# A change to a kernel

A Trainium2 kernel in raw Bass. Each change is traced through the code before it is run; then its result is given, and at the end why.

## The inputs

From the reference program:

~~~python
kernel_name = 'mk_prb_d1_jaxref_r8_3e673c'
~~~

The reference program's inputs, by name, type and shape:

~~~text
L0_attn_x: float32 [8, 512, 128]
L0_attn_ln_g: float32 [128]
L0_attn_ln_b: float32 [128]
L0_attn_combine_w: float32 [128, 256]
L0_attn_combine_b: float32 [128]
L0_attn_f_in_w: float32 [512, 128]
L0_attn_f_conv_w: float32 [256, 4]
L0_attn_f_conv_b: float32 [256]
L0_attn_f_x_w: float32 [40, 256]
L0_attn_f_dt_w: float32 [256, 8]
L0_attn_f_dt_b: float32 [256]
L0_attn_f_A_log: float32 [256, 16]
L0_attn_f_D: float32 [256]
L0_attn_f_out_w: float32 [128, 256]
L0_attn_b_in_w: float32 [512, 128]
L0_attn_b_conv_w: float32 [256, 4]
L0_attn_b_conv_b: float32 [256]
L0_attn_b_x_w: float32 [40, 256]
L0_attn_b_dt_w: float32 [256, 8]
L0_attn_b_dt_b: float32 [256]
L0_attn_b_A_log: float32 [256, 16]
L0_attn_b_D: float32 [256]
L0_attn_b_out_w: float32 [128, 256]
L0_ffn_router_w: float32 [8, 128]
L0_ffn_gate_w: float32 [8, 352, 128]
L0_ffn_up_w: float32 [8, 352, 128]
L0_ffn_down_w: float32 [8, 128, 352]
~~~

## The kernel

This version passes the check below. Parts that the changes do not touch are left out, as marked.

~~~python
import concourse.bass as bass
from concourse import mybir
from contextlib import ExitStack
F32 = mybir.dt.float32
I32 = mybir.dt.int32
U32 = mybir.dt.uint32
ALU = mybir.AluOpType
ACT = mybir.ActivationFunctionType
AX_X = mybir.AxisListType.X
P = 128
NB, L, H = 8, 512, 128
KB = L // P
NBLK = NB * KB
DI, DS, DR, NTAP = 256, 16, 8, 4
NDBC = DR + 2 * DS
G, DD = 4, 32
R = DS // G
J = DI // DD
RH = 2
NSTEP = J * R // RH
UNITS = 2 * NB
E, IF, IFP = 8, 352, 384
NCH = IFP // P
NTILE = NBLK + E - 1
# ... lines 25 to 57 stand in the diff
    return [b for b in range(NB) if gather_step(b) + k == m]
def late_step(b):
    return NSTEP * (2 * b + 2) + (7 if b < NB - 1 else 1)
# ... lines 61 to 69 stand in the diff
    return m + 1 - sum(x <= m for x in C_ON_DVE)
def c_on_dve(m):
    return sum(x <= m for x in C_ON_DVE)
def mamba_moe_kernel(nc, x, in_wT, conv_wT, x_wT, dt_wT, A_log, out_w, comb_wT, comb_b,
                     col_vectors, router_wT, gate_up, down, consts, out):
    ctx = ExitStack()
    with ctx:
        def sb(name, shape, dt=F32):
            return ctx.enter_context(nc.sbuf_tensor(name, shape, dt))
        def sem(name):
            return ctx.enter_context(nc.semaphore(name))
        def sems(name, n):
            return [sem(f"{name}{i}") for i in range(n)]
        def dram(name, shape, dt=F32):
            return nc.dram_tensor(name, shape, dt, kind="Internal").ap()
        xn_d = dram("xn_scratch", (NBLK * P, H))
        base_d = dram("base_scratch", (NBLK * P, H))
        attn_d = dram("attn_scratch", (NBLK * P, H))
        sorted_d = dram("sorted_tokens", (NTILE * P, H))
        ffn_d = dram("sorted_ffn", (NTILE * P, H))
        dbc_d = dram("dbc_scratch", (2, NDBC, L))
# ... lines 91 to 95 left out
        w_in = sb("w_in", [P, 2, NTAP + 1, DI])
# ... lines 97 to 99 left out
        w_out = sb("w_out", [P, 2, 2, H])
        cols = sb("cols", [P, 16])
        A_sb = sb("A_sb", [P, 2, J, R])
        rw = sb("rw", [P, E])
        comb_bias = sb("comb_bias", [1, H])
        xn = sb("xn", [P, KB, H])
        xn2 = sb("xn2", [P, KB, H])
        stats = sb("stats", [P, KB, 6])
        moments = sb("moments", [P, NB, KB, 2])
# ... lines 109 to 115 stand in the diff
        du = sb("du", [P, 3, L])
        zs = sb("zs", [P, 2, 2, L])
        dbc = sb("dbc", [NDBC, L])
        delta_rep = sb("delta_rep", [P, NP, 2, L])
        B_rep = sb("B_rep", [P, 2, R, L])
        C_rep = sb("C_rep", [P, 2, R, L])
        dA = sb("dA", [P, NA, R * L + 1])
        hs = sb("hs", [P, NH, RH * L])
        yg = sb("yg", [P, 2, 2, L])
        base_in = sb("base_in", [P, KB, H])
        gu_w = sb("gu_w", [P, NW, 2, IFP])
        dn_w = sb("dn_w", [P, ND, NCH, H])
        xs = sb("xs", [P, 2, H])
        xsT = sb("xsT", [P, 2, P])
        th_f = sb("th_f", [P, 3, IFP])
        up_f = sb("up_f", [P, 2, IFP])
        ys = sb("ys", [P, 2, H])
        fin = (sb("fin", [P, KB, H]), xn)
        attn_in = sb("attn_in", [P, 2, KB, H])
        xin = attn_in
        logits = sb("logits", [P, NBLK, E])
        pos_u = sb("pos_u", [P, NBLK], U32)
        ej_i = sb("ej_i", [P, NTILE], I32)
# ... lines 139 to 141 left out
        Y, F, M = bank("y"), bank("front"), bank("moe")
        in_b = ctx.enter_context(nc.psum_tensor("in_b", [P, R + 1, L], F32))
# ... lines 144 to 148 left out
        cwb = C_rep[:, 1, :, :].rearrange("p b c -> p (b c)").rearrange("p (d k c) -> p d k c", d=2, k=NTAP)
        inw_t = B_rep[:, 1, :, :].rearrange("p b c -> p (b c)")[:, 0:2 * 2 * DI].rearrange("p (d c) -> p d c", d=2)
        outw_t = hs[:, 0, 0:2 * DI].rearrange("p (d c) -> p d c", d=2)
        combw_t = hs[:, 1, 0:2 * H].rearrange("p (d o) -> p d o", d=2)
        def conv_bias(d, h):
            return cols[:, 2 * d + h:2 * d + h + 1]
        def dt_bias(d, h):
            return cols[:, 4 + 2 * d + h:5 + 2 * d + h]
        def scratch(i, n=NBLK * E):
            return gu_w[:, i // 3, :, :].rearrange("p a b -> p (a b)")[:, (i % 3) * 256:(i % 3) * 256 + n]
        in_front, in_rest = sem("in_front"), sem("in_rest")
        in_x = sems("in_x", 2)
        out_xn = sem("out_xn")
        out_base = sems("out_base", 2)
        in_again = sem("in_again")
        out_dbc = sem("out_dbc")
        in_bc = sems("in_bc", 2)
        in_pair = sems("in_pair", NP)
        in_base, out_attn = sem("in_base"), sem("out_attn")
        out_clear = sem("out_clear")
        in_sort, out_sort = sems("in_sort", 2), sems("out_sort", 2)
        in_xs = sems("in_xs", 2)
        in_expert, in_down = sems("in_expert", NW), sems("in_down", ND)
        out_ys = sems("out_ys", 2)
        in_gather = sems("in_gather", 2)
        in_attn, out_fin = sems("in_attn", 2), sems("out_fin", 2)
        pe_wout, pe_xn_turned, pe_logits, pe_x_turned = sem("pe_wout"), sem("pe_xn_turned"), sem("pe_logits"), sem("pe_x_turned")
        pe_in, pe_z, pe_dbc, pe_dt = sem("pe_in"), sem("pe_z"), sem("pe_dbc"), sem("pe_dt")
        pe_first, pe_du, pe_y, pe_out = sem("pe_first"), sem("pe_du"), sem("pe_y"), sem("pe_out")
# ... lines 178 to 184 stand in the diff
        dve_const, dve_win, dve_diag, dve_wout = sem("dve_const"), sem("dve_win"), sem("dve_diag"), sem("dve_wout")
        dve_norm, dve_shift = sem("dve_norm"), sem("dve_shift")
        dve_delta, dve_du = sem("dve_delta"), sem("dve_du")
        dve_mult, dve_scan, dve_C, dve_gated = sem("dve_mult"), sem("dve_scan"), sem("dve_C"), sem("dve_gated")
        dve_sum, dve_route = sem("dve_sum"), sem("dve_route")
        dve_late = sem("dve_late")
        pool_zero, pool_rstd, pool_base, pool_fin = sem("pool_zero"), sem("pool_rstd"), sem("pool_base"), sem("pool_fin")
        pool_delta, pool_du, pool_C = sem("pool_delta"), sem("pool_du"), sem("pool_C")
        pool_gated, pool_acted, pool_sum = sem("pool_gated"), sem("pool_acted"), sem("pool_sum")
# ... lines 194 to 205 left out
        def wait_gated(e, i):
            if i < 2 * UNITS - 1:
# ... lines 208 to 221 left out
        def wait_pair(e, q):
            if q == 0:
                e.wait_ge(act_first, 2)
            else:
                e.wait_ge(in_pair[q % NP], 32 * ((q - 1) // NP + 1 if q % NP else q // NP))
        def sync_program(e):
            e.dma_start(xin[:, 0, :, :], by_batch(x, 0)).then_inc(in_x[0], 16)
            e.dma_start(cwb.rearrange("p d k c -> p (d k c)"),
                        conv_wT.unsqueeze(0).broadcast_to([P, 2 * NTAP * DI])).then_inc(in_front, 16)
# ... lines 231 to 242 left out
            def store_dbc(v):
                e.wait_ge(act_dbc, v + 1)
# ... lines 245 to 247 left out
            def load_bc(v):
# ... lines 249 to 252 left out
                if v >= 2:
                    e.wait_ge(dve_mult, NSTEP * (v - 1))
                    wait_c(e, NSTEP * (v - 1) - 1)
                for dst, row in ((B_rep, DR), (C_rep, DR + DS)):
                    e.dma_start(dst[:, k, :, :].rearrange("p r t -> p (r t)"),
                                dbc_d[k, row:row + DS, :].rearrange("(g r) t -> g (r t)", g=G)
                                .unsqueeze(0).broadcast_to([DD, G, R * L])).then_inc(in_bc[k], 16)
            def load_pair(v, p):
# ... lines 261 to 264 left out
                for j in range(2):
                    c = (2 * p + j) % 4 * DD
                    e.dma_start(delta_rep[:, q % NP, j, :], tmpA[c:c + DD, p // 2, :]
                                .unsqueeze(1).broadcast_to([DD, G, L])).then_inc(in_pair[q % NP], 16)
# ... lines 269 to 274 left out
            for n in range(0, NTILE, KB):
                w = min(KB, NTILE - n)
                e.dma_start(flat[:, n:n + w, :],
                            up_f[:, :, :].rearrange("p a c -> p (a c)")[:, 0:w * H].rearrange(
                                "p (n h) -> p n h", h=H)).then_inc(out_clear, 16)
            for m in range(STEPS):
                u, s = divmod(m, NSTEP)
                for c in norms(m, 0):
# ... lines 283 to 288 left out
                for v in fronts(m, -10):
                    store_dbc(v)
                for v in fronts(m, -9):
                    load_bc(v)
                for v in fronts(m, -6):
                    load_pair(v, 0)
                for v in fronts(m, -5):
                    load_pair(v, 1)
                for v in fronts(m, -2):
                    load_pair(v, 2)
                if s == 2 and u < UNITS:
                    load_pair(u, 3)
                for c in norms(m, 2):
                    store_norm(c)
                for c in norms(m, 3):
                    store_base(c)
                if s == NSTEP - 2 and u % 2 == 1:
# ... lines 306 to 310 left out
                for b in range(NB):
                    if out_step(b, 6) == m:
                        wait_sum(e, b)
                        dst = out if b >= NB - LATE else attn_d
                        e.dma_start(by_batch(dst, b), base_in[:, :, :]).then_inc(out_attn, 16)
                for c in range(NB):
                    if R0 + 2 + 2 * c == m:
                        e.wait_ge(out_xn, 16 * (c + 1))
                        if c >= 2:
                            e.wait_ge(out_sort[c % 2], 64 * (c // 2))
# ... lines 321 to 327 stand in the diff
                        e.wait_ge(dve_route, N_TILE_EXPERT)
# ... lines 329 to 345 stand in the diff
                    if b < NB - LATE:
                        e.wait_ge(pool_fin, b + 1)
                        e.dma_start(by_batch(out, b), fin[b % 2][:, :, :]).then_inc(out_fin[b % 2], 16)
                for b in gathers(m, 0):
                    if b < NB - LATE:
                        e.wait_ge(out_attn, 16 * (b + 1))
# ... lines 352 to 359 left out
        def tensor_program(e):
            def turn_xn(c):
                e.wait_ge(act_xn, c + 1)
                if c == 0:
                    e.wait_ge(act_first, 2)
                else:
                    e.wait_ge(act_logits, c)
                for k in range(KB):
                    i = e.transpose(M[:, k * P:(k + 1) * P], xn[:, k, :], ident)
                i.then_inc(pe_xn_turned, 1)
            def router(c):
                e.wait_ge(act_xnT, c + 1)
                for k in range(KB):
                    i = e.matmul(M[:, k * E:(k + 1) * E], xnT[:, k * P:(k + 1) * P], rw[:, :], start=True, stop=True)
                i.then_inc(pe_logits, 1)
            def turn_x(b):
                e.wait_ge(act_xn2, b + 1)
# ... lines 377 to 383 stand in the diff
                    i = e.transpose(F[:, k * P:(k + 1) * P], xn2[:, k, :], ident)
                i.then_inc(pe_x_turned, 1)
            def in_proj(v, h, part):
                b, d = divmod(v, 2)
# ... lines 388 to 417 stand in the diff
                    i = e.matmul(F[0:NDBC, :], w_x[:, d, h, :], xi[:, v % 2, h, :], start=(h == 0), stop=(h == 1))
                i.then_inc(pe_dbc, 1)
            def dt_proj(v, h):
                d = v % 2
                if h:
                    e.wait_ge(act_dt, 2 * v + 1)
                else:
                    e.wait_ge(act_dbc, v + 1)
                e.matmul(F[:, :], w_dt[:, d, h * P:(h + 1) * P], dbc[0:DR, :], start=True, stop=True).then_inc(pe_dt, 1)
# ... lines 427 to 432 left out
            def first_pair():
                wait_delta(e, 0, 0)
                e.wait_ge(act_dt, 2)
                e.wait_ge(dve_wout, 1)
                for j in range(2):
                    e.matmul((F, M)[j][:, :], spread(j), tmpA[:, 0, :], start=True, stop=True).then_inc(pe_first, 1)
            def first_skip():
                e.wait_ge(dve_diag, 1)
                e.matmul(Y[:, :], diag_D[:, :], xi[:, 0, 0, :], start=True, stop=False, skip_group_check=True)
            def sum_states(u, p, rh):
                m = NSTEP * u + 4 * p
# ... lines 444 to 446 left out
                for r in range(RH):
                    for w in range(2):
                        c = (2 * p + w) % 4
                        i = e.matmul(Y[c * DD:(c + 1) * DD, :], sel, hs[:, (m + 2 * w + rh) % NH, r * L:(r + 1) * L],
                                     start=False, stop=(rh == 1 and r == RH - 1), skip_group_check=True)
                if rh:
# ... lines 453 to 459 stand in the diff
                    e.wait_ge(dve_const, 1)
                e.matmul(F[:, :].rearrange("p (k h) -> p k h", k=KB), ones[0:1, :],
                         comb_bias[:, :].unsqueeze(1).broadcast_to([1, KB, H]),
                         start=True, stop=False, skip_group_check=True)
            def out_mm(b, q):
                wait_gated(e, 4 * b + q)
                for k in range(KB):
                    i = e.matmul(F[:, k * H:(k + 1) * H], yg[:, q // 2, q % 2, k * P:(k + 1) * P],
# ... lines 468 to 470 left out
            for d in range(2):
                for h in range(2):
                    i = e.matmul(M[:, (2 * d + h) * H:(2 * d + h + 1) * H], outw_t[:, d, h * P:(h + 1) * P],
                                 combw_t[:, d, :], start=True, stop=True)
            i.then_inc(pe_wout, 1)
            turn_x(0)
            in_proj(0, 0, 0)
# ... lines 478 to 526 stand in the diff
                    for q in range(4):
                        if out_step(b, q) == m:
                            out_mm(b, q)
                if m == R0:
                    e.wait_ge(dve_route, N_PREFIX - 1)
                    e.matmul(M[:, 0:256], tri, scratch(0), start=True, stop=True)
                    e.matmul(M[:, 256:512], ones[:, :], scratch(0), start=True, stop=True).then_inc(pe_route, 1)
                if m == F0 + 5:
                    e.wait_ge(dve_route, N_PREFIX + 1)
                    e.wait_ge(in_xs[0], 16)
                    e.transpose(M[:, IFP:IFP + P], xs[:, 0, :], ident).then_inc(pe_xs, 1)
                for n in tiles_at(m, 8):
                    w = n % NW
                    e.wait_ge(act_xsT, n + 1)
                    if n:
                        e.wait_ge(act_up, n)
                    if n >= 3:
                        e.wait_ge(act_ys, n - 2)
                    e.wait_ge(in_expert[w], 16 * (n // NW + 1))
                    for c in range(NCH):
                        i = e.matmul(M[:, c * P:(c + 1) * P], gu_w[:, w, 0, c * P:(c + 1) * P], xsT[:, n % 2, :],
                                     start=True, stop=True)
                    i.then_inc(pe_gate, 1)
# ... lines 550 to 575 stand in the diff
            e.dma_start(A_sb[:, :, :, :], A_log).then_inc(in_rest, 16)
            e.dma_start(outw_t, out_w).then_inc(in_rest, 16)
            e.dma_start(combw_t, comb_wT).then_inc(in_rest, 16)
            e.dma_start(rw[:, :], router_wT).then_inc(in_rest, 16)
            e.dma_start(comb_bias[:, :], comb_b).then_inc(in_rest, 16)
            def normalize(dst, src, c, i, done):
                for k in range(KB):
                    o = e.activation(dst[:, k, :], src[:, k, :], ACT.Identity, scale=rstd[:, c, i, k:k + 1],
                                     bias=shift[:, c, i, k:k + 1])
# ... lines 585 to 597 left out
            def turned_xn(c):
                e.wait_ge(pe_xn_turned, c + 1)
                e.copy(xnT[:, :], M[:, :]).then_inc(act_xnT, 1)
            def keep_logits(c):
                e.wait_ge(pe_logits, c + 1)
                e.copy(logits[:, c * KB:(c + 1) * KB, :].rearrange("p k e -> p (k e)"),
                       M[:, 0:KB * E]).then_inc(act_logits, 1)
            def turned_x(b):
                e.wait_ge(pe_x_turned, b + 1)
# ... lines 607 to 627 stand in the diff
                    e.wait_ge(out_dbc, 16 * v)
                    e.wait_ge(pe_dt, 2 * v)
                e.copy(dbc[:, :], F[0:NDBC, :]).then_inc(act_dbc, 1)
            def dt_out(v, h):
                e.wait_ge(pe_dt, 2 * v + h + 1)
                if v >= 1:
                    wait_pair(e, 4 * (v - 1) + 2 * h)
                    wait_pair(e, 4 * (v - 1) + 2 * h + 1)
                e.activation(tmpA[:, h, :], F[:, :], ACT.Relu, bias=dt_bias(v % 2, h))
                e.activation(tmpB[:, h, :], F[:, :], ACT.Abs, bias=dt_bias(v % 2, h)).then_inc(act_dt, 1)
            def softplus(v):
                e.wait_ge(act_dt, 2 * v + 2)
                e.activation(tmpB[:, :, :], tmpB[:, :, :], ACT.Exp, scale=-1.0).then_inc(act_exp, 1)
                e.wait_ge(act_exp, v + 1)
                for h in range(2):
                    e.activation(tmpB[:, h, :], tmpB[:, h, :], ACT.Ln, bias=1.0).then_inc(act_log, 1)
            def next_y(i):
                u, h = divmod(i, 2)
# ... lines 646 to 648 left out
                e.copy(yg[:, u % 2, h, :], Y[:, :]).then_inc(act_y, 1)
                u, h = divmod(i + 1, 2)
                e.wait_ge(act_y, i + 1)
                e.wait_ge(act_xi, i + 2)
                e.activation(Y[:, :], xi[:, u % 2, h, :], ACT.Copy,
                             scale=cols[:, 8 + 2 * (u % 2) + h:9 + 2 * (u % 2) + h]).then_inc(act_D, 1)
            def decay(m):
                u, s = divmod(m, NSTEP)
# ... lines 657 to 660 left out
                if m == 0:
                    e.wait_ge(act_A, 2)
                    e.wait_ge(dve_const, 5)
                if m >= 2 * NA and m % 2 == 0:
                    e.wait_ge(dve_scan, m - 2 * NA + 2)
                src = delta_rep[:, q % NP, jj, 1:L] if d == 0 else delta_rep[:, q % NP, jj, 0:L - 1]
                for r in range(RH * rh, RH * rh + RH):
                    i = e.activation(dA[:, m // 2 % NA, r * L + 1:(r + 1) * L], src, ACT.Exp,
                                     scale=A_sb[:, d, 2 * p + jj, r:r + 1])
                i.then_inc(act_decay, 1)
            e.wait_ge(in_rest, 112)
            e.activation(A_sb[:, :, :, :], A_sb[:, :, :, :], ACT.Exp).then_inc(act_A, 1)
            e.wait_ge(act_A, 1)
# ... lines 674 to 683 stand in the diff
            softplus(0)
            for j in range(2):
                e.wait_ge(pe_first, j + 1)
# ... lines 687 to 701 stand in the diff
                    dt_out(v, 0)
# ... lines 703 to 709 stand in the diff
                        e.wait_ge(pe_out, 4 * b + 4)
                        if b == 0:
                            e.wait_ge(pe_logits, NB)
# ... lines 713 to 719 stand in the diff
                            e.wait_ge(out_clear, 160)
                        if n >= 2:
                            e.wait_ge(pool_acted, n - 1)
                        e.copy(up_f[:, n % 2, :], M[:, 0:IFP]).then_inc(act_up, 1)
                    if n >= 2:
                        e.wait_ge(pe_down, n - 1)
                        if n >= 4:
                            e.wait_ge(out_ys[n % 2], 16 * ((n - 2) // 2))
                        e.copy(ys[:, n % 2, :], M[:, IFP:IFP + H]).then_inc(act_ys, 1)
                if m == F0 + 6:
                    e.wait_ge(pe_xs, 1)
                    e.copy(xsT[:, 0, :], M[:, IFP:IFP + P]).then_inc(act_xsT, 1)
                for n in tiles_at(m, 9):
                    e.wait_ge(pe_gate, n + 1)
                    e.wait_ge(pe_xs, min(n + 2, NTILE))
                    if n >= 3:
                        e.wait_ge(pe_down, n - 2)
                    e.activation(th_f[:, n % 3, :], M[:, 0:IFP], ACT.Silu).then_inc(act_thf, 1)
                    if n + 1 < NTILE:
                        if n >= 1:
                            e.wait_ge(pe_up, n)
                        e.copy(xsT[:, (n + 1) % 2, :], M[:, IFP:IFP + P]).then_inc(act_xsT, 1)
                if m + LEAD < LAST:
# ... lines 743 to 752 stand in the diff
                    turned_x(b)
        def vector_program(e):
            def moments_of(c):
                e.wait_ge(in_x[c % 2], 16 * (c // 2 + 1))
                for k in range(KB):
                    o = e.bn_stats(stats[:, k, :], xin[:, c % 2, k, :])
# ... lines 759 to 773 left out
            def du_B(m):
                u, s = divmod(m, NSTEP)
# ... lines 776 to 784 left out
                e.tensor_tensor(to, in_b[:, R * (s // 2 % 2), :].unsqueeze(1).broadcast_to([P, R, L]), by,
                                ALU.mult).then_inc(dve_mult, 2)
            def scan(m, first, n):
                d = (m // NSTEP) % 2
                if m >= NH:
                    e.wait_ge(pe_y, (m + 1 - NH) // 4 + 1)
# ... lines 791 to 794 left out
                to = hs[:, m % NH:m % NH + 2, :].rearrange("p a c -> p (a c)")[:, first:first + n]
                low = m // 2 % 2
                b = in_b[:, low:low + R, :].rearrange("p r t -> p (r t)")[:, first:first + n]
                a = dA[:, m // 2 % NA, :]
                done = n // (RH * L)
# ... lines 800 to 804 left out
            def times_C(m):
                u, s = divmod(m, NSTEP)
                p, rh, jj = place(s)
                e.wait_ge(dve_scan, m + 1)
                e.tensor_tensor(hs[:, m % NH, :], hs[:, m % NH, :],
                                C_rep[:, u % 2, RH * rh:RH * rh + RH, :].rearrange("p r t -> p (r t)"),
                                ALU.mult).then_inc(dve_C, 1)
            def last_gate():
                u, h = UNITS - 1, 1
                e.wait_ge(pe_y, 4 * UNITS)
                e.wait_ge(pe_out, 4 * (u // 2))
                e.tensor_tensor(yg[:, u % 2, h, :], Y[:, :], zs[:, u % 2, h, :], ALU.mult).then_inc(dve_gated, 1)
            def last_out():
                e.wait_ge(pe_out, 4 * NB)
                e.wait_ge(dve_late, LATE)
                e.tensor_tensor(base_in[:, :, :].rearrange("p k h -> p (k h)"), F[:, :],
                                base_in[:, :, :].rearrange("p k h -> p (k h)"), ALU.add).then_inc(dve_sum, 1)
            def route():
                one, val, pref, cnt, cum, tmp = (scratch(i) for i in range(6))
                ke, ek = "p (k e) -> p k e", "p (e k) -> p e k"
                iota = cst[:, C_IOTA:C_IOTA + E].unsqueeze(1).broadcast_to([P, NBLK, E])
# ... lines 826 to 829 left out
                e.tensor_tensor(val.rearrange(ke, e=E), logits[:, :, :],
                                best.unsqueeze(2).broadcast_to([P, NBLK, E]), ALU.is_ge).then_inc(dve_route, 1)
                e.wait_ge(dve_route, 2)
                e.scalar_tensor_tensor(val.rearrange(ke, e=E), val.rearrange(ke, e=E), -float(E), iota,
                                       ALU.mult, ALU.add).then_inc(dve_route, 1)
                e.wait_ge(dve_route, 3)
                e.tensor_reduce(low, val.rearrange(ke, e=E), AX_X, ALU.min).then_inc(dve_route, 1)
                e.wait_ge(dve_route, 4)
                e.tensor_tensor(one.rearrange("p (e k) -> p k e", e=E), val.rearrange(ke, e=E),
                                low.unsqueeze(2).broadcast_to([P, NBLK, E]), ALU.is_equal).then_inc(dve_route, 1)
                e.wait_ge(pe_route, 1)
                e.tensor_copy(cnt, M[:, 256:512]).then_inc(dve_route, 1)
                e.tensor_copy(pref, M[:, 0:256]).then_inc(dve_route, 1)
# ... lines 843 to 850 left out
                total = cum.rearrange(ek, e=E)[:, :, NBLK - 1:NBLK].broadcast_to([P, E, NBLK])
                thr = cst[:, C_THR:C_THR + NBLK].unsqueeze(1).broadcast_to([P, E, NBLK])
                e.tensor_tensor(tmp.rearrange(ek, e=E), total, thr, ALU.is_gt).then_inc(dve_route, 1)
                e.wait_ge(dve_route, 11)
                ntile, end, first = small[:, 0:E], small[:, E:2 * E], small[:, 2 * E:3 * E]
                e.tensor_reduce(ntile, tmp.rearrange(ek, e=E), AX_X, ALU.add).then_inc(dve_route, 1)
                e.wait_ge(dve_route, 12)
                e.tensor_tensor_scan(end, ones[:, 0:E], ntile, 0.0, ALU.mult, ALU.add).then_inc(dve_route, 1)
# ... lines 859 to 861 left out
                e.scalar_tensor_tensor(
                    pref.rearrange(ek, e=E), first.unsqueeze(2).broadcast_to([P, E, NBLK]), float(P),
                    pref.rearrange(ek, e=E), ALU.mult, ALU.add).then_inc(dve_route, 1)
                e.wait_ge(dve_route, 15)
                e.tensor_tensor(pref, pref, one, ALU.mult).then_inc(dve_route, 1)
                e.wait_ge(dve_route, 16)
# ... lines 868 to 874 stand in the diff
                    ALU.is_le).then_inc(dve_route, 1)
                e.wait_ge(dve_route, 20)
                e.tensor_reduce(tmp[:, 0:NTILE], te.rearrange("p (n e) -> p n e", e=E), AX_X,
                                ALU.add).then_inc(dve_route, 1)
                e.wait_ge(dve_route, 21)
# ... lines 880 to 887 stand in the diff
            for d in range(2):
                e.tensor_tensor(w_in[:, d, 0:NTAP, :],
                                inw_t[:, d, 0:DI].unsqueeze(1).broadcast_to([P, NTAP, DI]),
                                cwb[:, d, :, :], ALU.mult).then_inc(dve_win, 1)
                e.tensor_copy(w_in[:, d, NTAP, :], inw_t[:, d, DI:2 * DI]).then_inc(dve_win, 1)
# ... lines 893 to 896 left out
            e.tensor_copy(w_out[:, :, :, :].rearrange("p d h o -> p (d h o)"), M[:, :]).then_inc(dve_wout, 1)
            for h in range(2):
# ... lines 899 to 901 left out
                e.wait_ge(act_xi, h + 1)
                e.tensor_tensor(du[:, du_slot(0, h), :], tmpA[:, h, :], xi[:, 0, h, :], ALU.mult).then_inc(dve_du, 1)
            for m in range(STEPS):
                u, s = divmod(m, NSTEP)
                for c in norms(m, 1):
                    if c:
                        moments_of(c)
                for c in norms(m, 2):
                    if c:
                        shifts(c)
                for b in range(NB - LATE, NB):
                    if late_step(b) == m:
                        e.wait_ge(in_gather[b % 2], 64 * (b // 2 + 1))
                        e.wait_ge(in_base, 16 * (b + 1))
                        e.tensor_tensor(base_in[:, :, :], base_in[:, :, :], fin[b % 2][:, :, :],
                                        ALU.add).then_inc(dve_late, 1)
                if out_step(NB - 1, 6) == m:
# ... lines 919 to 925 stand in the diff
                elif m < LAST - 1:
                    scan(m - 1, 0, R * L)
                elif m == LAST - 1:
                    for first in (0, RH * L):
                        scan(m - 1, first, RH * L)
# ... lines 931 to 933 left out
        def gpsimd_program(e):
            def inverse_root(c):
                e.wait_ge(dve_norm, 4 * c + 4)
                if c == 0:
                    e.wait_ge(dve_const, 2)
# ... lines 939 to 947 left out
            for m in range(STEPS):
                u, s = divmod(m, NSTEP)
                for c in norms(m, 1):
                    if c:
                        inverse_root(c)
                for c in norms(m, 2):
                    add_base(c)
                for h in range(2):
                    for v in fronts(m, -7 + h):
                        e.wait_ge(act_log, 2 * v + h + 1)
                        e.tensor_tensor(tmpA[:, h, :], tmpA[:, h, :], tmpB[:, h, :], ALU.add).then_inc(pool_delta, 1)
                        e.wait_ge(pool_delta, 2 * (v - 1) + h + 1)
                        e.wait_ge(act_xi, 2 * v + h + 1)
                        if v >= 1 + h:
# ... lines 962 to 974 stand in the diff
                                    ALU.mult).then_inc(pool_acted, 1)
                for b in range(NB - 1):
                    if out_step(b, 6) == m:
                        e.wait_ge(act_out, b + 1)
                        if b >= NB - LATE:
# ... lines 980 to 984 left out
                for c in range(NB):
                    for k in range(KB):
                        if R0 + 3 + 2 * c + k // 2 == m:
# ... lines 988 to 992 left out
                            e.indirect_dma_start(
                                out=sorted_d, out_offset=bass.IndirectOffsetOnAxis(
# ... lines 995 to 1002 left out
                for b in gathers(m, 0):
                    if b == 0:
                        e.wait_ge(out_ys[0], 16 * (NTILE + 1) // 2)
                        e.wait_ge(out_ys[1], 16 * (NTILE // 2))
# ... lines 1007 to 1012 left out
                    for k in range(KB):
                        e.indirect_dma_start(
                            out=fin[b % 2][:, k, :], out_offset=None, in_=ffn_d,
                            in_offset=bass.IndirectOffsetOnAxis(
                                ap=pos_u[:, b * KB + k:b * KB + k + 1], axis=0)).then_inc(in_gather[b % 2], 16)
                if m < LAST and m not in C_ON_DVE:
# ... lines 1019 to 1022 left out
                    e.tensor_tensor(hs[:, m % NH, :], hs[:, m % NH, :],
# ... lines 1024 to 1031 left out
def shape_constants():
# ... lines 1033 to 1037 left out
    c[:, C_IOTA:C_IOTA + E] = np.arange(E)
    c[:, C_THR:C_THR + NBLK] = P * np.arange(NBLK)
    c[:, C_NOTFIRST:C_NOTFIRST + E * NBLK] = np.tile(np.arange(NBLK) > 0, E)
    c[:, C_TILE:C_TILE + NTILE] = np.arange(NTILE)
    c[:, C_SPREAD:C_SPREAD + 4 * P] = np.repeat(np.eye(P), G, axis=1)
    return c
def kernel(**inputs):
# ... lines 1045 to 1052 left out
    gate_up = np.zeros((E, P, 2, IFP), np.float32)
    gate_up[:, :, 0, :IF] = a["L0_ffn_gate_w"].transpose(0, 2, 1)
    gate_up[:, :, 1, :IF] = a["L0_ffn_up_w"].transpose(0, 2, 1)
    down = np.zeros((E, IFP, H), np.float32)
    down[:, :IF] = a["L0_ffn_down_w"].transpose(0, 2, 1)
    arrays = {
        "x": a["L0_attn_x"].reshape(NBLK * P, H),
        "in_wT": both("in_w", lambda w: w.T).transpose(1, 0, 2),
        "conv_wT": both("conv_w", lambda w: w.T).reshape(2 * NTAP * DI),
# ... lines 1062 to 1066 left out
        "comb_wT": a["L0_attn_combine_w"].T.reshape(2, P, H).transpose(1, 0, 2),
        "comb_b": a["L0_attn_combine_b"].reshape(1, H),
# ... lines 1069 to 1072 left out
        "gate_up": gate_up.reshape(E, P, 2 * IFP),
        "down": down.reshape(E, NCH, P, H).transpose(0, 2, 1, 3).reshape(E, P, NCH * H),
# ... lines 1075 to 1082 left out
    out = nc.dram_tensor("out_0", (NBLK * P, H), F32, kind="ExternalOutput").ap()
    mamba_moe_kernel(nc, *args, out)
    r = run_bass_kernel_spmd(nc, [fed], core_ids=[0])
    return r.results[0]["out_0"].reshape(NB, L, H)
~~~

## The check

Each version is built for the chip and then run in the instruction-level simulator with its race detector on. The run must end, and the outputs must be finite and agree with the reference within bounds. A version can fail by a data race, a semaphore race, a deadlock, NaN or inf, wrong values, a read of memory that it has not written, or a refusal by the build. The simulator fills memory that was never written with NaN and refuses most reads of bytes that still belong to an earlier tile.

## Change 1, to the kernel above

~~~diff
--- before.py
+++ after.py
@@ -25,33 +25,32 @@
 EPS = 1e-5
 LAST = UNITS * NSTEP
 NP = 3
-NA, NH = 3, 8
+NA, NH = 3, 10
 LEAD = 4
 LATE = 2
-NW, ND = 3, 4
+NW, ND = 2, 2
 C_ON_DVE = (LAST - 5, LAST - 3, LAST - 1)
 C_ID, C_TRI, C_SEL, C_IOTA, C_THR, C_NOTFIRST, C_TILE = 0, 128, 256, 288, 296, 328, 584
 C_SPREAD = C_TILE + NTILE
 C_END = C_SPREAD + 4 * P
 NCOL = 14
 def front_step(v, k):
-    return max(NSTEP * v + k, 0)
+    return NSTEP * v + k
 def fronts(m, k):
     return [v for v in range(1, UNITS) if front_step(v, k) == m]
 def turns(m, k):
     return [b for b in range(1, NB) if NSTEP * 2 * b + k == m]
 def ln_step(c, part):
-    if c == 0:
-        return (0, 0, 0, 1, 2)[part]
-    return (0, 1, 3, 4, 5)[part] if c == 1 else 2 + 4 * (c - 2) + (0, 4, 6, 7, 8)[part]
+    if c < 2:
+        return ((0, 0, 0, 1, 2, 3), (0, 1, 3, 4, 5, 6))[c][part]
+    return 2 + 3 * (c - 2) + (2, 5, 6, 7, 8, 9)[part]
 def norms(m, part):
     return [c for c in range(NB) if ln_step(c, part) == m]
-R0 = ln_step(NB - 1, 4) + 1
-F0 = R0 + 24
-G0 = F0 + 3 * NTILE + 17
+R0 = ln_step(NB - 1, 5) + 1
+F0 = R0 + 20
+G0 = F0 + 7 * NTILE // 2 + 17
 def tiles_at(m, k, more=0):
-    n, off = divmod(m - F0 - k, 3)
-    return [n] if off == 0 and 0 <= n < NTILE + more else []
+    return [n for n in range(NTILE + more) if F0 + 7 * n // 2 + k == m]
 def gather_step(b):
     return G0 + 4 * b if b >= NB - LATE else max(G0 + 4 * b, NSTEP * (2 * b + 2) + 10)
 def gathers(m, k):
@@ -61,9 +60,9 @@
 def out_step(b, k):
     s0 = NSTEP * (2 * b + 1)
     if b < NB - 1:
-        return s0 + NSTEP + (9, 9, 9, 9, 9, 10, 11)[k]
-    return s0 + (15, 15, 16, NSTEP + 4, 15, NSTEP + 4, NSTEP + 4)[k]
-STEPS = max(LAST + 4, late_step(NB - 1) + 1, out_step(NB - 1, 6) + 1, gather_step(NB - 1) + 9)
+        return s0 + NSTEP + (10, 10, 10, 10, 10, 11, 12)[k]
+    return s0 + (16, 16, 17, NSTEP + 6, 16, NSTEP + 6, NSTEP + 6)[k]
+STEPS = max(LAST + 6, late_step(NB - 1) + 1, out_step(NB - 1, 6) + 1, gather_step(NB - 1) + 9)
 def place(s):
     return s // 4, s % 2, (s // 2) % 2
 def c_on_pool(m):
@@ -109,7 +108,7 @@
         rstd = sb("rstd", [P, NB, 2, KB])
         shift = sb("shift", [P, NB, 2, KB])
         xnT = sb("xnT", [P, L])
-        xpad = sb("xpad", [P, 2, L + 6])
+        xpad = sb("xpad", [P, L + 6])
         xi = sb("xi", [P, 2, 2, L])
         tmpA = sb("tmpA", [P, 2, L])
         tmpB = sb("tmpB", [P, 2, L])
@@ -178,7 +177,8 @@
         pe_route, pe_xs, pe_gate, pe_up, pe_down = sem("pe_route"), sem("pe_xs"), sem("pe_gate"), sem("pe_up"), sem("pe_down")
         act_xnT, act_logits, act_xpad = sem("act_xnT"), sem("act_logits"), sem("act_xpad")
         act_xn, act_xn2 = sem("act_xn"), sem("act_xn2")
-        act_xi, act_zs, act_dbc, act_dt = sem("act_xi"), sem("act_zs"), sem("act_dbc"), sem("act_dt")
+        act_xin, act_xi, act_z, act_zs = sem("act_xin"), sem("act_xi"), sem("act_z"), sem("act_zs")
+        act_dbc, act_dt = sem("act_dbc"), sem("act_dt")
         act_exp, act_log, act_A, act_decay = sem("act_exp"), sem("act_log"), sem("act_A"), sem("act_decay")
         act_first, act_thf, act_xsT, act_ys = sem("act_first"), sem("act_thf"), sem("act_xsT"), sem("act_ys")
         act_y, act_D, act_up, act_out = sem("act_y"), sem("act_D"), sem("act_up"), sem("act_out")
@@ -321,7 +321,6 @@
                         e.wait_ge(out_base[c % 2], 64)
                         e.dma_start(attn_in[:, c % 2, :, :], by_batch(xn_d, c)).then_inc(in_sort[c % 2], 16)
                 for n in tiles_at(m, 0):
-                    w = n % NW
                     if n == 0:
                         e.wait_ge(out_sort[0], 256)
                         e.wait_ge(out_sort[1], 256)
@@ -329,17 +328,19 @@
                     if n >= 2:
                         e.wait_ge(pe_xs, n - 1)
                     e.dma_start(xs[:, n % 2, :], sorted_d[n * P:(n + 1) * P, :]).then_inc(in_xs[n % 2], 16)
+                for n in tiles_at(m, 5):
                     if n >= NW:
                         e.wait_ge(pe_up, n - NW + 1)
                     ex = e.value_load(ej_i[0:1, n:n + 1], min_val=0, max_val=E - 1)
-                    e.dma_start(gu_w[:, w, :, :].rearrange("p a c -> p (a c)"),
-                                gate_up[bass.ds(ex, 1)].rearrange("a p c -> p (a c)")).then_inc(in_expert[w], 16)
+                    e.dma_start(gu_w[:, n % NW, :, :].rearrange("p a c -> p (a c)"),
+                                gate_up[bass.ds(ex, 1)].rearrange("a p c -> p (a c)")).then_inc(in_expert[n % NW], 16)
+                for n in tiles_at(m, 11):
                     if n >= ND:
                         e.wait_ge(pe_down, n - ND + 1)
                     ex = e.value_load(ej_i[0:1, n:n + 1], min_val=0, max_val=E - 1)
                     e.dma_start(dn_w[:, n % ND, :, :].rearrange("p a c -> p (a c)"),
                                 down[bass.ds(ex, 1)].rearrange("a p c -> p (a c)")).then_inc(in_down[n % ND], 16)
-                for n in tiles_at(m, 17):
+                for n in tiles_at(m, 18):
                     e.wait_ge(act_ys, n + 1)
                     e.dma_start(ffn_d[n * P:(n + 1) * P, :], ys[:, n % 2, :]).then_inc(out_ys[n % 2], 16)
                 for b in gathers(m, 8):
@@ -377,7 +378,7 @@
                 if b == 0:
                     e.wait_ge(in_front, 64)
                 else:
-                    e.wait_ge(act_dt, 2 * (2 * b - 1) + 2)
+                    e.wait_ge(act_z, 2 * (2 * b - 1) + 2)
                     if b >= 2:
                         e.wait_ge(act_out, b - 1)
                 for k in range(KB):
@@ -388,30 +389,32 @@
                 if part:
                     pass
                 elif h:
-                    e.wait_ge(act_xi, 2 * v + 1)
+                    e.wait_ge(act_xin if v else act_xi, 2 * v + 1)
                 elif d == 0:
                     e.wait_ge(act_xpad, b + 1)
                     if v == 0:
                         e.wait_ge(dve_win, 4)
                 else:
-                    e.wait_ge(act_dt, 2 * (v - 1) + 2)
+                    e.wait_ge(act_z, 2 * (v - 1) + 2)
                 for k in range(2 * part, 2 * part + 2):
                     at = k if d == 0 else 2 * (NTAP - 1) - k
-                    i = e.matmul(F[:, :], w_in[:, d, k, h * P:(h + 1) * P], xpad[:, b % 2, at:at + L],
+                    i = e.matmul(F[:, :], w_in[:, d, k, h * P:(h + 1) * P], xpad[:, at:at + L],
                                  start=(k == 0), stop=(k == NTAP - 1))
                 if part:
                     i.then_inc(pe_in, 1)
             def z_proj(v, h):
                 b, d = divmod(v, 2)
                 if h:
-                    e.wait_ge(act_zs, 2 * v + 1)
+                    e.wait_ge(act_z, 2 * v + 1)
+                elif v:
+                    e.wait_ge(act_dt, 2 * v + 2)
                 else:
-                    e.wait_ge(act_xi, 2 * v + 2)
-                e.matmul(F[:, :], w_in[:, d, NTAP, h * P:(h + 1) * P], xpad[:, b % 2, 3:3 + L],
+                    e.wait_ge(act_first, 2)
+                e.matmul(F[:, :], w_in[:, d, NTAP, h * P:(h + 1) * P], xpad[:, 3:3 + L],
                          start=True, stop=True).then_inc(pe_z, 1)
             def x_proj(v):
                 d = v % 2
-                e.wait_ge(act_zs, 2 * v + 2)
+                e.wait_ge(act_xi, 2 * v + 2)
                 if v == 0:
                     e.wait_ge(in_rest, 112)
                 for h in range(2):
@@ -453,7 +456,7 @@
                     i.then_inc(pe_y, 1)
             def bias_mm(b):
                 if b < NB - 1:
-                    e.wait_ge(act_dt, 2 * (2 * b + 3) + 2)
+                    e.wait_ge(act_z, 2 * (2 * b + 3) + 2)
                 else:
                     e.wait_ge(act_out, NB - 1)
                 if b == 0:
@@ -478,49 +481,70 @@
             in_proj(0, 0, 1)
             in_proj(0, 1, 0)
             in_proj(0, 1, 1)
-            z_proj(0, 0)
-            z_proj(0, 1)
             x_proj(0)
             dt_proj(0, 0)
             dt_proj(0, 1)
             first_pair()
             spread_du(0, 0)
             first_skip()
+            z_proj(0, 0)
             for m in range(STEPS):
                 u, s = divmod(m, NSTEP)
                 if m % 2 and m + 1 < LAST:
                     v, k = divmod(m + 1, NSTEP)
                     spread_du(v, k // 2)
-                if m >= 5 and m - 5 < LAST and (m - 5) % 4 == 0:
-                    u2, s2 = divmod(m - 5, NSTEP)
+                for n in tiles_at(m, 10, 2):
+                    e.wait_ge(act_thf, min(n + 1, NTILE))
+                    e.wait_ge(act_xsT, min(n + 2, NTILE))
+                    if n >= NTILE:
+                        e.wait_ge(act_up, NTILE)
+                    if n > NTILE:
+                        e.wait_ge(act_ys, NTILE - 1)
+                    if n >= 2:
+                        e.wait_ge(pool_acted, n - 1)
+                        e.wait_ge(in_down[(n - 2) % ND], 16 * ((n - 2) // ND + 1))
+                    for c in range(NCH if n >= 2 else 0):
+                        i = e.matmul(M[:, IFP:IFP + H], th_f[:, (n - 2) % 3, c * P:(c + 1) * P],
+                                     dn_w[:, (n - 2) % ND, c, :], start=(c == 0), stop=(c == NCH - 1))
+                    if n >= 2:
+                        i.then_inc(pe_down, 1)
+                    for c in range(NCH if n < NTILE else 0):
+                        i = e.matmul(M[:, c * P:(c + 1) * P], gu_w[:, n % NW, 1, c * P:(c + 1) * P], xsT[:, n % 2, :],
+                                     start=True, stop=True)
+                    if n < NTILE:
+                        i.then_inc(pe_up, 1)
+                if m >= 7 and m - 7 < LAST and (m - 7) % 4 == 0:
+                    u2, s2 = divmod(m - 7, NSTEP)
                     sum_states(u2, s2 // 4, 0)
-                if m >= 6 and m - 6 < LAST and (m - 6) % 4 == 0:
-                    u2, s2 = divmod(m - 6, NSTEP)
+                if m >= 8 and m - 8 < LAST and (m - 8) % 4 == 0:
+                    u2, s2 = divmod(m - 8, NSTEP)
                     sum_states(u2, s2 // 4, 1)
-                for c in norms(m, 2):
+                for c in norms(m, 3):
                     turn_xn(c)
-                for c in norms(m, 3):
+                for c in norms(m, 4):
                     router(c)
                 for b in turns(m, -18):
                     turn_x(b)
-                for v in fronts(m, -17):
+                if m == 0:
+                    z_proj(0, 1)
+                for v in fronts(m, -15):
                     in_proj(v, 0, 0)
-                for v in fronts(m, -16):
+                for v in fronts(m, -14):
                     in_proj(v, 0, 1)
-                for v in fronts(m, -15):
+                for v in fronts(m, -13):
                     in_proj(v, 1, 0)
-                for v in fronts(m, -14):
+                for v in fronts(m, -12):
                     in_proj(v, 1, 1)
-                for v in fronts(m, -13):
-                    z_proj(v, 0)
-                for v in fronts(m, -12):
-                    z_proj(v, 1)
                 for v in fronts(m, -11):
                     x_proj(v)
                 for v in fronts(m, -10):
                     dt_proj(v, 0)
                 for v in fronts(m, -9):
                     dt_proj(v, 1)
+                for v in fronts(m, -8):
+                    z_proj(v, 0)
+                for v in fronts(m, -7):
+                    z_proj(v, 1)
                 for b in range(NB):
                     if out_step(b, 4) == m:
                         bias_mm(b)
@@ -550,26 +574,6 @@
                     if n + 1 < NTILE:
                         e.wait_ge(in_xs[(n + 1) % 2], 16 * ((n + 1) // 2 + 1))
                         e.transpose(M[:, IFP:IFP + P], xs[:, (n + 1) % 2, :], ident).then_inc(pe_xs, 1)
-                for n in tiles_at(m, 9, 2):
-                    e.wait_ge(act_thf, min(n + 1, NTILE))
-                    e.wait_ge(act_xsT, min(n + 2, NTILE))
-                    if n >= NTILE:
-                        e.wait_ge(act_up, NTILE)
-                    if n > NTILE:
-                        e.wait_ge(act_ys, NTILE - 1)
-                    if n >= 2:
-                        e.wait_ge(pool_acted, n - 1)
-                        e.wait_ge(in_down[(n - 2) % ND], 16 * ((n - 2) // ND + 1))
-                    for c in range(NCH if n >= 2 else 0):
-                        i = e.matmul(M[:, IFP:IFP + H], th_f[:, (n - 2) % 3, c * P:(c + 1) * P],
-                                     dn_w[:, (n - 2) % ND, c, :], start=(c == 0), stop=(c == NCH - 1))
-                    if n >= 2:
-                        i.then_inc(pe_down, 1)
-                    for c in range(NCH if n < NTILE else 0):
-                        i = e.matmul(M[:, c * P:(c + 1) * P], gu_w[:, n % NW, 1, c * P:(c + 1) * P], xsT[:, n % 2, :],
-                                     start=True, stop=True)
-                    if n < NTILE:
-                        i.then_inc(pe_up, 1)
         def scalar_program(e):
             e.dma_start(w_x[:, :, :, :], x_wT).then_inc(in_rest, 16)
             e.dma_start(w_dt[:, :, :], dt_wT).then_inc(in_rest, 16)
@@ -607,21 +611,32 @@
                 if b == 0:
                     e.wait_ge(dve_const, 4)
                     e.wait_ge(in_front, 64)
-                if b >= 2:
-                    e.wait_ge(pe_z, 2 * (2 * b - 3) + 2)
-                e.activation(xpad[:, b % 2, 3:3 + L], F[:, :], ACT.Identity,
+                if b:
+                    e.wait_ge(pe_z, 2 * (2 * b - 1) + 2)
+                e.activation(xpad[:, 3:3 + L], F[:, :], ACT.Identity,
                              scale=cols[:, 12:13], bias=cols[:, 13:14]).then_inc(act_xpad, 1)
-            def xi_act(v, h):
+            def first_xi(h):
+                e.wait_ge(pe_in, h + 1)
+                e.activation(xi[:, 0, h, :], F[:, :], ACT.Silu, bias=conv_bias(0, h)).then_inc(act_xi, 1)
+            def keep_xi(v, h):
                 e.wait_ge(pe_in, 2 * v + h + 1)
                 if v >= 2:
                     e.wait_ge(act_D, 2 * (v - 2) + 1)
                     wait_du(e, v - 2, 1)
-                e.activation(xi[:, v % 2, h, :], F[:, :], ACT.Silu, bias=conv_bias(v % 2, h)).then_inc(act_xi, 1)
-            def z_act(v, h):
+                e.activation(xi[:, v % 2, h, :], F[:, :], ACT.Identity, bias=conv_bias(v % 2, h)).then_inc(act_xin, 1)
+            def keep_z(v, h):
                 e.wait_ge(pe_z, 2 * v + h + 1)
                 if v >= 2:
                     wait_gated(e, 2 * (v - 2) + h)
-                e.activation(zs[:, v % 2, h, :], F[:, :], ACT.Silu).then_inc(act_zs, 1)
+                e.copy(zs[:, v % 2, h, :], F[:, :]).then_inc(act_z, 1)
+            def silu(v):
+                if v < UNITS:
+                    e.wait_ge(act_xin, 2 * v + 2)
+                    t = xi[:, v % 2, :, :]
+                    e.activation(t, t, ACT.Silu).then_inc(act_xi, 2)
+                e.wait_ge(act_z, 2 * (v - 1) + 2)
+                t = zs[:, (v - 1) % 2, :, :]
+                e.activation(t, t, ACT.Silu).then_inc(act_zs, 2)
             def dbc_out(v):
                 e.wait_ge(pe_dbc, v + 1)
                 if v >= 1:
@@ -674,10 +689,8 @@
             e.mul(A_sb[:, :, :, :], A_sb[:, :, :, :], -1.0).then_inc(act_A, 1)
             norm_two(0)
             turned_x(0)
-            xi_act(0, 0)
-            xi_act(0, 1)
-            z_act(0, 0)
-            z_act(0, 1)
+            first_xi(0)
+            first_xi(1)
             dbc_out(0)
             dt_out(0, 0)
             dt_out(0, 1)
@@ -687,15 +700,17 @@
                 e.copy(delta_rep[:, 0, j, :], (F, M)[j][:, :]).then_inc(act_first, 1)
             for m in range(LEAD):
                 decay(m)
+            keep_z(0, 0)
             for m in range(STEPS):
-                for v in fronts(m, -15):
-                    xi_act(v, 0)
+                if m == 0:
+                    keep_z(0, 1)
                 for v in fronts(m, -13):
-                    xi_act(v, 1)
-                for v in fronts(m, -12):
-                    z_act(v, 0)
+                    keep_xi(v, 0)
                 for v in fronts(m, -11):
-                    z_act(v, 1)
+                    keep_xi(v, 1)
+                    silu(v)
+                if m == front_step(UNITS, -11):
+                    silu(UNITS)
                 for v in fronts(m, -10):
                     dbc_out(v)
                 for v in fronts(m, -9):
@@ -703,7 +718,15 @@
                 for v in fronts(m, -8):
                     dt_out(v, 1)
                     softplus(v)
-                if m % 8 == 3 and 0 <= m // 8 - 1 < 2 * UNITS - 1:
+                for v in fronts(m, -7):
+                    keep_z(v, 0)
+                for v in fronts(m, -6):
+                    keep_z(v, 1)
+                for c in norms(m, 4):
+                    turned_xn(c)
+                for c in norms(m, 5):
+                    keep_logits(c)
+                if m % 8 == 5 and 0 <= m // 8 - 1 < 2 * UNITS - 1:
                     next_y(m // 8 - 1)
                 for b in range(NB - 1):
                     if out_step(b, 5) == m:
@@ -713,7 +736,7 @@
                         else:
                             e.wait_ge(pool_sum, b)
                         e.copy(xnT[:, :], F[:, :]).then_inc(act_out, 1)
-                for n in tiles_at(m, 10, 2):
+                for n in tiles_at(m, 11, 2):
                     if n < NTILE:
                         e.wait_ge(pe_up, n + 1)
                         if n == 0:
@@ -743,10 +766,6 @@
                     decay(m + LEAD)
                 for c in norms(m, 2):
                     norm_one(c)
-                for c in norms(m, 3):
-                    turned_xn(c)
-                for c in norms(m, 4):
-                    keep_logits(c)
                 for b in turns(m, -19):
                     norm_two(b)
                 for b in turns(m, -17):
@@ -868,7 +887,7 @@
                 e.tensor_reduce(low, pref.rearrange("p (e k) -> p k e", e=E), AX_X, ALU.add).then_inc(dve_route, 1)
                 e.wait_ge(dve_route, 17)
                 e.tensor_copy(pos_u[:, :], low).then_inc(dve_route, 2)
-                te = scratch(6, NTILE * E)
+                te = th_f[:, :, :].rearrange("p a c -> p (a c)")[:, 0:NTILE * E]
                 e.tensor_tensor(
                     te.rearrange("p (n e) -> p n e", e=E), end.unsqueeze(1).broadcast_to([P, NTILE, E]),
                     cst[:, C_TILE:C_TILE + NTILE].unsqueeze(2).broadcast_to([P, NTILE, E]),
@@ -880,8 +899,8 @@
                 e.tensor_scalar(ej_i[:, :], tmp[:, 0:NTILE], float(E - 1), None, ALU.min).then_inc(dve_route, 1)
             e.memset(ones[:, :], 1.0).then_inc(dve_const, 1)
             e.memset(neg_half[:, :], -0.5).then_inc(dve_const, 1)
-            e.memset(xpad[:, :, 0:NTAP - 1], 0.0).then_inc(dve_const, 1)
-            e.memset(xpad[:, :, L + NTAP - 1:], 0.0).then_inc(dve_const, 1)
+            e.memset(xpad[:, 0:NTAP - 1], 0.0).then_inc(dve_const, 1)
+            e.memset(xpad[:, L + NTAP - 1:], 0.0).then_inc(dve_const, 1)
             e.memset(dA[:, :, 0:R * L + 1:L], 0.0).then_inc(dve_const, 1)
             moments_of(0)
             e.wait_ge(in_front, 64)
@@ -919,7 +938,7 @@
                     last_out()
                 if m == R0:
                     route()
-                if m == LAST + 3:
+                if m == LAST + 5:
                     last_gate()
                 if m < LAST and m % 2 == 0:
                     du_B(m)
@@ -962,13 +981,13 @@
                             e.wait_ge(pe_du, J * (v - 1 - h) + 4 + 4 * h)
                         e.tensor_tensor(du[:, du_slot(v, h), :], tmpA[:, h, :], xi[:, v % 2, h, :],
                                         ALU.mult).then_inc(pool_du, 1)
-                if m % 8 == 4 and 0 <= m // 8 - 1 < 2 * UNITS - 1:
+                if m % 8 == 6 and 0 <= m // 8 - 1 < 2 * UNITS - 1:
                     i = m // 8 - 1
                     k = (slice(None), i // 2 % 2, i % 2, slice(None))
                     e.wait_ge(act_y, i + 1)
                     e.wait_ge(act_zs, i + 1)
                     e.tensor_tensor(yg[k], yg[k], zs[k], ALU.mult).then_inc(pool_gated, 1)
-                for n in tiles_at(m, 11):
+                for n in tiles_at(m, 12):
                     e.wait_ge(act_up, n + 1)
                     e.wait_ge(act_thf, n + 1)
                     e.tensor_tensor(th_f[:, n % 3, :], th_f[:, n % 3, :], up_f[:, n % 2, :],
~~~

### Trace

1. Hunks in order.
- Constants: NH 8→10 (`hs` grows), NW 3→2, ND 4→2 (`gu_w`, `dn_w` shrink); `ln_step` gains part 5; R0, F0, G0, `tiles_at` (3.5 steps per tile), `out_step`, STEPS retimed.
- `xpad` loses its double buffer.
- New semaphores `act_xin`, `act_z`.
- Sync: gate/up load at tile offset 5, down load at 11, `ys` store at 18.
- `turn_x`, `in_proj`, `z_proj`, `x_proj`, `bias_mm`: new waits guarding bank F.
- Tensor order: z projection after dt; down/up block at offset 10, early in the step; `sum_states` lag 7/8; `turn_xn`/`router` at parts 3/4.
- Scalar: `first_xi`, `keep_xi`, `keep_z`, `silu`; `turned_xn`/`keep_logits` at parts 4/5; `next_y` at m%8==5; up/ys copies at 11.
- Vector: `te` moves into `th_f`; `xpad` memsets; `last_gate` at LAST+5.
- Pool: gating at m%8==6, `pool_acted` at offset 12.

2. Numbers. R=4, J=8, NSTEP=8·4/2=16, UNITS=16, LAST=256, NTILE=39. `ln_step(7,5)`=2+15+9=26, so R0=27, F0=47, G0=47+136+17=200.

3. Counts of `act_xin`. The only increment is in `keep_xi`: `.then_inc(act_xin, 1)`. `keep_xi` is called only under `fronts`, which iterates `range(1, UNITS)`. Unit 0 uses `first_xi`, which increments `act_xi`, not `act_xin`. So after `keep_xi(v,0)` the count is 2(v−1)+1=2v−1, and after `keep_xi(v,1)` it is 2v. The total is 30.

4. Does the tensor wait match? `in_proj`: `e.wait_ge(act_xin if v else act_xi, 2 * v + 1)` for h=1, part 0. For v=0 it waits `act_xi`≥1, met by `first_xi(0)`. For v=1, at step 16−13=3, it waits `act_xin`≥3. Scalar at step 3 runs `keep_xi(1,0)` after `pe_in`≥3, which `in_proj(1,0,1)` at step 2 supplies; the count becomes 1. The next increment, `keep_xi(1,1)` at step 5, waits `pe_in`≥4, and `pe_in` reaches 4 only in `in_proj(1,1,1)` at step 4, which stands behind the blocked wait on the tensor queue. On the printed lines the tensor engine needs 3, the count stops at 1, and Scalar waits on the tensor engine.

5. Is there a second mismatch of the same size? `silu(1)` waits `act_xin`≥`2 * v + 2`=4, directly after `keep_xi(1,1)` which leaves 2; Scalar is the sole incrementer and would block on itself. `silu(15)` needs 32 against a total of 30. Both waits assume two increments for unit 0.

6. Could another printed line supply those two? `act_xin` is created in this diff, so any increment must be an added line. The added lines that name it: the declaration, the `in_proj` wait, `keep_xi`, the `silu` wait. `first_xi` reads `.then_inc(act_xi, 1)`. Unchanged left-out code cannot name a semaphore that did not exist. `sem(name)` takes no initial value, and the kernel's other counts (e.g. `act_xi` ≥ h+1 for the first writes) start from zero. The shortfall of 2 stands on every schedule.

7. Does an earlier fault come before step 3? Prologue, bank F. Tensor: `x_proj(0)` waits `act_xi`≥2, so both `first_xi` reads of F are complete. `dt_proj(0,0)` waits `act_dbc`≥1, `dt_proj(0,1)` waits `act_dt`≥1, `first_pair` waits `act_dt`≥2. `z_proj(0,0)` waits `act_first`≥2, after the copies out of F and M. `keep_z(0,0)` waits `pe_z`≥1; `z_proj(0,1)` waits `act_z`≥1; `keep_z(0,1)` waits `pe_z`≥2. `in_proj(1,0,0)` at step 1 waits `act_z`≥2. `keep_xi(1,0)` waits `pe_in`≥3. Each hand-over of F has its wait.

8. Prologue cycles? Scalar runs `decay(0..3)` before `keep_z(0,0)`. Part of `decay` is left out; printed waits are `act_A`, `dve_const`, and `dve_scan` only for m≥6. `decay(0..3)` uses pair 0, produced by `act_first`. `spread_du(0,0)` is left out. Tensor `z_proj(0,0)` itself waits only for `act_first`, issued earlier on Scalar. No printed cycle before step 3.

9. Dropping `max(…,0)` in `front_step`: the smallest offset under `fronts` is now −15, giving step 1 for v=1; sync uses −10. No unit loses a call. `turns` with b≥1 gives 32−19=13 at the earliest on Scalar.

10. `xpad` single buffer. `turned_x(b)` waits `pe_z`≥2(2b−1)+2=4b, the completion of `z_proj(2b−1,1)`, the last reader of batch b−1 in tensor order; the Trainium skill, TensorE: Matmul & The Clock Gate, states that matmuls complete in program order. For b=1: `z_proj(1,1)` at step 9, `turn_x(1)` at 14 waiting `act_z`≥4 (`keep_z(1,1)`, step 10), `turned_x(1)` at 15. Memsets cover columns 0:3 and 515:518, with `dve_const` counts unchanged. This closes.

11. `act_xi` and `act_zs` counts. `first_xi` gives 2, `silu(v)` adds 2: 2v+2, matching `x_proj`. `act_zs` after `silu(v)` is 2v; pool gating i=0 at step 14 needs 1 (step 5); i=30 at step 254 needs 31, given by `silu(16)` at step 245 (32). `last_gate` has no `act_zs` wait but lies far beyond step 3. `keep_z(v,h)` waits the gate of unit v−2, which itself follows the `silu` of that slot. These would be consistent were step 4 passed.

12. Early norm moves. `turn_xn(0)` at step 1 waits `act_xn`≥1 and `act_first`≥2; `turned_xn(0)` at Scalar step 2, `router(0)` at tensor step 2 waits `act_xnT`≥1; `keep_logits(0)` at step 3. M's earlier vector read has `dve_wout`, waited in `first_pair`. These steps complete, and the tensor engine reaches the wait of step 4.

13. Scratch and space. `scratch(i)` for i≤5 indexes `gu_w[:, i // 3]` ≤1, valid for NW=2; `te` needs 312 of 1152 elements of `th_f`. Per partition: `hs` +2·4096=+8192 B; `gu_w` −3072; `dn_w` −2·1536=−3072; `xpad` −2072; net −24 B. `NH`=10 is even, so `m % NH:m % NH + 2` stays in range for even starts. Two more semaphores (`act_xin`, `act_z`), but three fewer in `in_expert` and `in_down`, so one fewer in all. In-place Silu on an SBUF fp32 [128,2,512] view is an ordinary ScalarE operand. The routing, expert pipeline and tail start at step 27 or later and are never reached.

14. Weighing. The `act_xin` shortfall is certain on every schedule: tensor blocks at step 3 waiting for 3 with the count at 1, Scalar blocks at step 5 waiting `pe_in`≥4. The accesses before it are ordered by the waits of steps 7 and 12, and no build refusal is visible. Possible races in the retimed expert pipeline would come later. The forecast is a deadlock.

Verdict before the run: it deadlocks (chance of passing: 3 in 100).

### Result

The version deadlocked.

~~~text
DeadlockException: Deadlock detected!
simulate(): machine quiescent with 20 timeline(s) still parked — deadlock:
  Core 0: ACT waits for PE, PE waits for ACT.
  Core 0: ACT is stuck at I-4492 (Activation, kernel.py:626): pe_in (Sem139) is 3 and must be >= 4. PE I-2001 (Matmult, kernel.py:401) would add 1, but comes 8 instructions after I-1992, where PE is stuck; 28 more instructions would add to it.
  Core 0: PE is stuck at
~~~

## Trying a fix

Steps 3 to 6 found this. ACT's `pe_in` 3, needing 4, is `keep_xi(1, 1)`; PE's missing increment lies in `in_proj(1, 1, 1)`, behind its `act_xin` wait. Both `act_xin` waits must drop unit 0's two, which `first_xi` never adds.

~~~diff
--- before.py
+++ after.py
@@ -390,5 +390,5 @@
                     pass
                 elif h:
-                    e.wait_ge(act_xin if v else act_xi, 2 * v + 1)
+                    e.wait_ge(act_xin if v else act_xi, 2 * v - 1 if v else 1)
                 elif d == 0:
                     e.wait_ge(act_xpad, b + 1)
@@ -632,5 +632,5 @@
             def silu(v):
                 if v < UNITS:
-                    e.wait_ge(act_xin, 2 * v + 2)
+                    e.wait_ge(act_xin, 2 * v)
                     t = xi[:, v % 2, :, :]
                     e.activation(t, t, ACT.Silu).then_inc(act_xi, 2)
~~~

`keep_xi(v, 0)` brings `act_xin` to 2v-1 and `keep_xi(v, 1)` to 2v, exactly what the two waits now ask; unit 0 keeps `act_xi` at 1. Bank F and the in-place Silu stay guarded. The `act_z` counts include unit 0 and need no shift. No space is added. The risk is a second fault in the retimed norm, expert or tail parts, partly behind left-out lines; the printed counts there agree, so a pass is likelier than not. Chance of passing: 82 in 100.

The patched version failed with a data race.

~~~text
PsumBankConflict: PSUM bank conflict (core 0): PE WRITE(moe) and the earlier Activation READ(moe) both use PSUM bank 2, partitions 0-31, and nothing orders them: the earlier instruction is Activation instruction #869 and engine PE is only synchronized with Activation instructions through #868. Two engines may not access one 2048-byte PSUM bank within the same 32-partition quadrant at the same time, reads included and whether or not their bytes overlap (here partitions 0-127 on Activation and 0-127 on PE): the bank is one single-ported RAM per partition and the hardware does not arbitrate. On trn2 the NEFF runs to completion and NRT reports TRAINIUM_NC_ERROR_TYPE_PSUM_COLLISION (NRT_EXEC_COMPLETED_WITH_ERR, code 1004), a colliding read can return corrupted data and a colliding Activation or DVE write is mostly dropped; measured for every pairing of a PE write, an Activation read or write and a DVE read or write in one block, clean across quadrants and across banks. Order the two with a semaphore wait, or put them on different banks. (neuron-cc's scheduler fences such pairs, in a pass 
~~~

### A second try, on top of the first

The first fault is gone: the run ends no longer in the `act_xin` deadlock, and another fault that it hid shows. PE writes bank M ("moe") beside an ACT read, #869, with PE ordered only through #868. The likely pair, which also fits a rough count of ACT instructions, is in the expert tail. In the tile loop at offset 11, n = 38, ACT copies `up_f` (`act_up` 39), then `ys` (`act_ys` 37). The PE block with n = 39 waits `act_up` 39 but no `act_ys`, since `if n > NTILE` is false; no gate of tile 39 exists to add one. Its `pe_down` matmuls overwrite what that copy reads. Earlier blocks wait for a later `act_xsT`. The retiming likely removed an incidental ordering. The block needs `act_ys` n-2: 37 at n = 39, 38 at n = 40.

~~~diff
--- before.py
+++ after.py
@@ -499,6 +499,6 @@
                     if n >= NTILE:
                         e.wait_ge(act_up, NTILE)
-                    if n > NTILE:
-                        e.wait_ge(act_ys, NTILE - 1)
+                    if n >= NTILE:
+                        e.wait_ge(act_ys, n - 2)
                     if n >= 2:
                         e.wait_ge(pool_acted, n - 1)
~~~

At n = 39 the wait for 37 covers the `ys` copy that directly follows the last `up_f` copy; at n = 40 the value stays 38. No cycle arises: that copy needs only `pe_down` 37, given by block 38, and an earlier `ys` store. Earlier blocks and the gates already cover every ACT read of M on the printed lines. The count and space totals do not change. What remains is a misread pair or a later fault in the gather tail. Chance of passing: 84 in 100.

The patched version passed the check.

The pass confirms both `act_xin` counts and, as the second patch changed only the `act_ys` wait, the missing order in block 39; no chip ran it. The patch cures both faults and gives up no part of the change, only an unsafe overlap. The first try's "the printed counts there agree" was false: block 39 lacked `act_ys` 37. "Earlier blocks wait for a later `act_xsT`" fails at n = 38, where `act_thf` 39 gives the order.

## Why change 1 failed

Two rules decide the case, the first from the code: a wait cannot pass a count that its increments never reach. Before change 1 `in_proj` waited on `act_xi`, which unit 0 also raised, so `2 * v + 1` was the right count there. The same formula on `act_xin` is not. The repaired wait still stands for the read of F by `keep_xi(v, 0)`.

The second comes from the Trainium skill, PSUM — Partial Sum Buffer: two engines may not access one bank in one quadrant at the same time, whichever bytes each touches. An `act_up` count covers the copies up to its own and not the `ys` copy behind it in the ACT queue. In the tail, where no further gate adds its wait, some other wait must order the `ys` copy before the matmuls; the patch names its count directly. The kernel before change 1 had the same waits in this block and passed, so its order there came from elsewhere.

The Trainium skill, Debugging Trainium Hangs, lists unsatisfiable semaphore waits as a cause of hangs, so a chip would hang too on the first fault (not run).

The trace in hindsight. Steps 3 and 4 decided the deadlock, and both hold. The `silu` wait of step 5 was not reached in the first run, and no run tested its mend alone. Steps 8 and 12 rested partly on left-out lines (`decay`, `spread_du`); the first run got past them. Step 14 left the retimed expert pipeline open: the first try showed a missing order in its tail, and the patched version passed.

To carry over. When a change splits one semaphore into two and the first unit keeps incrementing the old one, recount every wait on the new semaphore from its own increments instead of carrying over the old formula. When a change retimes a pipeline, check the last iterations on their own, since waits that the steady state supplies are missing there.
